# A change to a kernel

A Trainium2 kernel in raw Bass. Each change is traced through the code before it is run; then its result is given, and at the end why.

## The inputs

The reference program's inputs, by name, type and shape:

~~~text
L0_attn_x: float32 [8, 1024, 256]
L0_attn_ln_w: float32 [256]
L0_attn_ln_b: float32 [256]
L0_attn_in_proj_w: float32 [256, 1312]
L0_attn_conv_w: float32 [768, 4]
L0_attn_conv_b: float32 [768]
L0_attn_dt_bias: float32 [32]
L0_attn_A_log: float32 [32]
L0_attn_D_skip: float32 [32]
L0_attn_rms_w: float32 [512]
L0_attn_out_proj_w: float32 [512, 256]
L0_attn_mlp_w1: float32 [256, 1024]
L0_attn_mlp_b1: float32 [1024]
L0_attn_mlp_w2: float32 [1024, 256]
L0_attn_mlp_b2: float32 [256]
L0_ffn_w1_w: float32 [1024, 256]
L0_ffn_w1_s: float32 [1024]
L0_ffn_w2_w: float32 [1024, 256]
L0_ffn_w2_s: float32 [1024]
L0_ffn_h1_w: float32 [1024, 1024]
L0_ffn_h1_s: float32 [1024]
L0_ffn_h2_w: float32 [1024, 1024]
L0_ffn_h2_s: float32 [1024]
L0_ffn_w3_w: float32 [256, 1024]
L0_ffn_w3_s: float32 [256]
L0_c: float32 [8, 256]
L0_wmod: float32 [256, 1536]
~~~

## The kernel

This version passes the check below. Parts that the changes do not touch are left out, as marked.

~~~python
from contextlib import ExitStack
import concourse.bass as bass
from concourse import mybir
ALU = mybir.AluOpType
ACT = mybir.ActivationFunctionType
AX = mybir.AxisListType
F32 = mybir.dt.float32
F32R = mybir.dt.float32r
BF16 = mybir.dt.bfloat16
I32 = mybir.dt.int32
P = 128
B, L, D = 8, 1024, 256
HALF = 512
NU = L // HALF
NC = HALF // P
KD = D // P
NH, HD, DS = 32, 16, 128
DI = NH * HD
QI = DI // P
HQ = P // HD
XM = (DI + 2 * DS) // P
CONV = DI + 2 * DS
TAPS = 4
# ... lines 24 to 27 left out
NG = NH // G4
# ... lines 29 to 31 left out
def start(eng, counts):
    for count in counts:
        for s in count.sems:
            eng.sem_inc(s, START)
class Handover:
    def __init__(self, sem, name, keys, slots, fills=1, uses=1, both=True):
        self.full_sems = [sem(f"{name}_full{i}") for i in range(slots)]
        self.free_sems = [sem(f"{name}_free{i}") for i in range(slots)] if both else None
        self.place = {k: (i % slots, i // slots) for i, k in enumerate(keys)}
        self.rounds = [len(range(i, len(keys), slots)) for i in range(slots)]
        self.fills, self.uses = fills, uses
        self.sems = self.full_sems + (self.free_sems or [])
    def slot(self, key):
        return self.place[key][0]
    def full(self, key):
        return self.full_sems[self.slot(key)]
    def free(self, key):
        return self.free_sems[self.slot(key)]
    def turn(self, b, key):
        s, n = self.place[key]
        return b * self.rounds[s] + n
    def filled(self, b, key):
        return (self.turn(b, key) + 1) * self.fills + START
    def filled_before(self, b, key):
        return self.turn(b, key) * self.fills + START
    def used(self, b, key):
        return (self.turn(b, key) + 1) * self.uses + START
    def used_before(self, b, key):
        return self.turn(b, key) * self.uses + START
class Count:
    def __init__(self, sem, name, per):
        self.sem, self.per = sem(name), per
        self.sems = [self.sem]
    def at(self, b, n):
        return b * self.per + n + START
# ... lines 67 to 76 left out
def ffn_bank_order():
    for u in range(NU):
        for m in range(KF):
            yield (u, "a", m)
            yield (u, "g", m)
        yield from ((u, "h1", m) for m in range(KF))
        yield from ((u, "h2", m) for m in range(KF))
        yield from ((u, "o", j) for j in range(NC // 2))
BLOCKS = B * NU
CHUNKS = BLOCKS * NC
SPAN = NC * NG
# ... lines 88 to 141 stand in the diff
            if n == DT_AT:
# ... lines 143 to 153 stand in the diff
def build(nc, x, ln_w, ln_b, w_in, conv_w, conv_b, dt_bias, a_log, d_skip, rms_w, w_out, m1, b1, m2,
          b2, w1, s1, w2, s2, h1, sh1, h2, sh2, w3, s3, cT, wmod, out):
    top = ExitStack()
    with top:
        def sem(name):
            return top.enter_context(nc.semaphore(name))
        def keep(name, shape, dt=F32):
            return top.enter_context(nc.sbuf_tensor(name, shape, dt))
# ... lines 162 to 170 left out
        ident = keep("ident", [P, P])
        ones = keep("ones", [P, P])
# ... lines 173 to 178 left out
        with ExitStack() as mlp_weights:
            def shared(name, shape, dt=F32):
                return mlp_weights.enter_context(nc.sbuf_tensor(name, shape, dt))
# ... lines 182 to 199 left out
def mixer(nc, ctx, sem, g):
    ident, ones, neg_half = g["ident"], g["ones"], g["neg_half"]
    mod_d, o1_d = g["mod_d"], g["o1_d"]
    s_fill, s_const = g["s_fill"], g["s_const"]
    lnw, lnb, b1c, b2r = (g[n] for n in ("lnw", "lnb", "b1c", "b2r"))
    def sb(name, shape, dt=F32):
        return ctx.enter_context(nc.sbuf_tensor(name, shape, dt))
# ... lines 207 to 212 left out
    dtb = sb("dtb", [P, 1])
    nega = sb("nega", [P, 1])
    dsk = sb("dsk", [P, QI])
    tri = sb("tri", [P, P])
    pick = sb("pick", [96, QI, P], BF16)
    cleft = [sb(f"cleft{j}", [LEFT, NC, P], BF16) for j in range(2)]
    cright = [sb(f"cright{j}", [LEFT, NH, P], BF16) for j in range(2)]
    state = sb("state", [P, DI])
    cin = sb("cin", [P, XM, TAPS - 1 + HALF])
# ... lines 222 to 231 stand in the diff
    c_yread = Count(sem, "yin_read", 0)
    c_yused = Count(sem, "addends_used", 0)
    c_yg = Count(sem, "y_gated", 0)
    c_yh = Count(sem, "y_hi_made", 0)
    c_yl = Count(sem, "y_lo_made", 0)
# ... lines 237 to 257 left out
    with ExitStack() as own:
        def tmp(name, shape, dt=F32):
            return own.enter_context(nc.sbuf_tensor(name, shape, dt))
# ... lines 261 to 267 left out
        mp = own.enter_context(nc.psum_tensor("mp", [B, 3, 512], F32))
# ... lines 269 to 300 left out
        def _(act):
# ... lines 302 to 318 left out
            nc.scalar.activation(nega[:], nega[:], ACT.Exp).then_inc(s_a, 1)
        @block.tensor
        def _(pe):
            pe.wait_ge(s_silu, 1)
            for j in range(3):
                for k in range(KD):
                    mm = pe.matmul(mp[:, j, :], ct[:, k, :], wm[:, k, j * 512:(j + 1) * 512],
                                   start=(k == 0), stop=(k == KD - 1))
            mm.then_inc(s_mod, 1)
        @block.vector
        def _(dve):
            dve.memset(ones[:], 1.0).then_inc(s_const, 1)
# ... lines 331 to 338 left out
            for j in (1, 4):
                dve.tensor_scalar(mod[:, j * D:(j + 1) * D], mod_p[:, j * D:(j + 1) * D], 1.0, None,
                                  ALU.add).then_inc(s_modrow, 1)
            for i, j in enumerate((2, 5)):
                gp = mod_p[:, j * D:(j + 1) * D]
                dve.tensor_scalar(ga_a[:, 0, :], gp, 0.0, 2.0, ALU.is_ge, ALU.mult).then_inc(s_small, 1)
                dve.tensor_scalar(ga_a[:, 1, :], gp, -1.0, None, ALU.mult).then_inc(s_small, 1)
# ... lines 346 to 351 left out
                dve.tensor_tensor(mod[:, j * D:(j + 1) * D], ga_a[:, 0, :], ga_a[:, 1, :],
                                  ALU.mult).then_inc(s_modrow, 1)
# ... lines 354 to 356 left out
            for i, (_, halves, k, n) in enumerate(splits):
                dve.wait_ge(s_stage, 16 * (i + 1))
                w = stage[:, 0:k * n].rearrange("p (k n) -> p k n", k=k)
                if i == 1:
                    dve.wait_ge(s_vec, 16)
                    for q in range(k):
                        last = dve.tensor_scalar(w[:, q, :], w[:, q, :], rmsw[:, q:q + 1], None, ALU.mult)
                    last.then_inc(s_const, 1)
# ... lines 365 to 369 left out
        def _(pool):
# ... lines 371 to 373 left out
            for j in range(2):
                pool.memset(cleft[j][:], 1.0)
                last = pool.memset(cright[j][:], 0.0)
            last.then_inc(s_fill, 1)
# ... lines 378 to 383 left out
            for j in range(3):
# ... lines 385 to 387 left out
                for r in range(2):
                    v = cright[r][0:96, :, :]
                    last = pool.affine_select(out=v, in_=v, compare_op=ALU.not_equal, fill=-1.0,
                                              base=-NH * j, pattern=[[-1, NH], [0, P]], channel_multiplier=1)
                last.then_inc(s_fill, 1)
                pool.wait_ge(s_fill, 3 + j)
            for j in range(2):
# ... lines 395 to 398 left out
                last = pool.affine_select(out=v, in_=v, compare_op=ALU.is_ge, fill=NEVER,
                                          base=(LEFT - 96 - 4) * STRIP, pattern=[[0, NH], [1, P]],
                                          channel_multiplier=-STRIP)
            last.then_inc(s_fill, 1)
# ... lines 403 to 416 left out
    drelu = sb("drelu", [P, P])
# ... lines 418 to 427 left out
    wv = sb("wv", [P, P])
    cend = sb("cend", [P, 1])
    dend = sb("dend", [P, P])
    dtw = [sb(f"dtw{r}", [P, 2, NC, NH]) for r in range(2)]
    dec = [sb(f"dec{r}", [P, NC, NH]) for r in range(2)]
    xw = [sb(f"xw{j}", [P, DI]) for j in range(2)]
    bt = [sb(f"bt{j}", [P, P]) for j in range(2)]
    gm = [sb(f"gm{j}", [P, P]) for j in range(2)]
    mh = [sb(f"mh{j}", [P, G4, P]) for j in range(MH)]
# ... lines 437 to 444 left out
    rms = sb("rms", [P, 1])
    o1 = sb("o1", [P, NC, D])
# ... lines 447 to 462 stand in the diff
                released(eng, ("yoff", q))
        def tokens(q):
# ... lines 465 to 468 left out
        def _(sp):
            def load(j):
                if j % NU == 0:
                    sp.dma_start(shsc[:], mod_d[j // NU, 0:2 * D].rearrange("(j d) -> j d", d=D)
                                 .partition_broadcast(P)).then_inc(h_shsc.full(j // NU), 16)
                sp.dma_start(xs[:], g["x"][j // NU, rows_of(j), :].rearrange("(c p) d -> p c d", p=P))\
# ... lines 475 to 481 stand in the diff
                        .then_inc(h_right.full(q), 16)
# ... lines 483 to 491 stand in the diff
                                     parts[j % 2][NH * c:NH * (c + 1), r, :]).then_inc(h_left.full(j), 16)
            load(0)
            for j in range(2):
                sp.wait_ge(c_norm.sem, c_norm.at(0, j + 1))
                load(j + 1)
                if j == 0:
                    decay_left(0)
                    decay_right(0)
# ... lines 500 to 512 stand in the diff
                    sp.wait_ge(c_norm.sem, c_norm.at(0, i + 3))
                    load(i + 3)
# ... lines 515 to 524 left out
            sp.wait_ge(c_stored.sem, c_stored.at(0, 16 * BLOCKS))
            sp.wait_ge(s_copy, 80 * B)
        @block.tensor
        def _(pe):
            def product(o, left, right, first=True, last=True):
                for n, (a, c) in enumerate(((0, 0), (0, 1), (1, 0))):
# ... lines 531 to 548 stand in the diff
                    released(pe, ("bt", q))
                    if q >= 2:
                        pe.wait_ge(c_yread.sem, c_yread.at(0, q - 1))
                pe.wait_ge(h_mh.full(key), h_mh.filled(0, key))
                for j in range(G4):
                    h = G4 * i + j
                    row = HD * 2 * (h % HQ // 2)
                    mm = pe.matmul(yin[q % 2][row:row + 2 * HD, h // HQ, :],
                                   xpad[q % 2][:, h // 2, h % 2, :, :].rearrange("s w d -> s (w d)"),
                                   mh[h_mh.slot(key)][:, j, :], start=(h % 2 == 0), stop=(h % 2 == 1),
                                   tile_position=(0, row))
                mm.then_inc(h_mh.free(key), 1)
            def state_decay(q):
                key = ("ec", q)
                o = fresh(key)
# ... lines 564 to 570 stand in the diff
                o = fresh(key)
                for f in range(QI):
                    product(o[:, 0:D], [y[:, f, :] for y in (yh, yl)], [w[:, f, :] for w in wout],
                            f == 0, f == QI - 1)
# ... lines 575 to 581 stand in the diff
                o = fresh(key)
# ... lines 583 to 594 stand in the diff
                key = ("xT", q)
# ... lines 596 to 607 stand in the diff
                    pe.wait_ge(c_norm.sem, c_norm.at(0, j + 1))
# ... lines 609 to 615 stand in the diff
                o = fresh(key)
                for c in range(NC):
# ... lines 618 to 624 stand in the diff
                for k in range(KD):
                    if m == QI:
# ... lines 627 to 641 stand in the diff
                if has_chunk(q):
# ... lines 643 to 660 stand in the diff
                    if n == DT_AT:
                        steps(j)
                    if n in CONV_AT:
                        in_proj(j, QI + CONV_AT.index(n))
                    if n == DTW_AT:
                        weights_by_token(j)
                    if n in Z_AT:
                        in_proj(j, Z_AT.index(n))
# ... lines 669 to 692 stand in the diff
                key = ("in", j, QI + m)
                made(act, key)
                if m == 0:
                    act.wait_ge(c_tail.sem, c_tail.at(0, j))
                    if j >= 2:
# ... lines 698 to 710 stand in the diff
                act.wait_ge(c_conv.sem, c_conv.at(0, XM * (j + 1)))
                nc.scalar.activation(xc[j % 2][:], xc[j % 2][:], ACT.Silu).then_inc(c_xc.sem, 1)
            def weights(j):
                act.wait_ge(c_cum.sem, c_cum.at(0, j + 1))
                nc.scalar.activation(cend[:], cum[:, P - 1:P], ACT.Exp)
                nc.scalar.activation(wexp[:], cum[:], ACT.Exp, bias=cum[:, P - 1:P], scale=-1.0)\
                    .then_inc(c_wexp.sem, 1)
            def state_decay(q):
                key = ("ec", q)
                made(act, key)
# ... lines 721 to 727 stand in the diff
                    made(act, ("op", q - 1))
                nc.scalar.activation(yh[:], yg[:], ACT.Copy).then_inc(c_yh.sem, 1)
                nc.scalar.activation(ysq[:], yg[:], ACT.Square).then_inc(c_ysq.sem, 1)
            for S in range(FIRST, LAST):
                q, i = divmod(S, NG)
# ... lines 733 to 741 stand in the diff
                        affine(j, AFFINE_AT.index(n))
                    if n == SOFTPLUS_AT:
                        softplus(j)
                    if n in EVAC_AT:
                        conv_in(j, EVAC_AT.index(n))
                    if n == WEXP_AT:
                        weights(j)
                    if n in Z_EVAC_AT:
# ... lines 750 to 753 left out
        def _(pool):
# ... lines 755 to 757 left out
            def rms_power(q):
                pool.wait_ge(c_mean.sem, c_mean.at(0, q + 1))
                pool.tensor_tensor(rms[:], ms[:], neg_half[:, 0:1], ALU.pow).then_inc(c_rms.sem, 1)
            def gated(q):
                added(pool, q)
                if q:
                    pool.wait_ge(c_ysq.sem, c_ysq.at(0, q))
                if has_off(q):
                    pool.tensor_tensor(yg[:], yin_s[:], yoff_s[:], ALU.add).then_inc(c_yused.sem, 1)
                else:
                    pool.sem_inc(s_fill, 1)
                    pool.tensor_copy(yg[:], yin_s[:]).then_inc(c_yused.sem, 1)
# ... lines 770 to 772 left out
                pool.tensor_tensor(yg[:], yg[:], sz[q // NC % 2][:, :, tokens(q)], ALU.mult).then_inc(c_yg.sem, 1)
            def y_low(q):
                pool.wait_ge(c_yh.sem, c_yh.at(0, q + 1))
                pool.tensor_tensor(yl[:], yg[:], yh[:].bitcast(F32), ALU.subtract).then_inc(c_yl.sem, 1)
            power(1)
            power(2)
            for S in range(FIRST, LAST):
                q, i = divmod(S, NG)
# ... lines 781 to 792 stand in the diff
            def mark(ins):
                ins.then_inc(own_dve.sem, 1)
# ... lines 795 to 797 left out
            def statistics(src):
                for c in range(NC):
                    last = dve.bn_stats(stats[:, c, :], src[:, c, :])
# ... lines 801 to 803 left out
                for c in range(NC):
                    last = dve.bn_aggr(mv[:, c, :], stats[:, c, :])
                mark(last)
                settled()
                dve.tensor_scalar(var[:], mv[:, :, 1], EPS, None, ALU.add).then_inc(c_stat.sem, 1)
            def normalise(dst, src, turn):
                dve.wait_ge(c_rstd.sem, c_rstd.at(0, turn))
                for c in range(NC):
                    last = dve.tensor_scalar(dst[:, c, :], src[:, c, :], mv[:, c, 0:1], rstd[:, c:c + 1],
                                             ALU.subtract, ALU.mult)
                return last
            def layer_norms(j, part):
                r = res[j % 3]
                if part == 0:
                    dve.wait_ge(h_x.full(j), h_x.filled(0, j))
# ... lines 819 to 821 left out
                elif part == 2:
                    if j % NU == 0:
                        dve.wait_ge(h_shsc.full(j // NU), h_shsc.filled(0, j // NU))
# ... lines 825 to 877 left out
            def weights(j):
                dve.wait_ge(c_wexp.sem, c_wexp.at(0, j + 1))
                dve.tensor_scalar(dend[:], ident[:], cend[:], None, ALU.mult)
                dve.tensor_tensor(wv[:], wexp[:], dtv[:], ALU.mult).then_inc(c_wv.sem, 1)
# ... lines 882 to 896 left out
            def keep_tail(j):
                dve.wait_ge(c_conv.sem, c_conv.at(0, XM * (j + 1)))
                tail = cin[:, :, 0:TAPS - 1]
                if j % NU < NU - 1:
                    dve.tensor_copy(tail, cin[:, :, HALF:]).then_inc(c_tail.sem, 1)
                else:
                    dve.memset(tail, 0.0).then_inc(c_tail.sem, 1)
            def weights_by_token(j):
# ... lines 905 to 916 stand in the diff
                key = ("xT", q)
                made(dve, key)
                xt = tile(key)[:].rearrange("s (h d) -> s h d", d=HD)
                for w in range(2):
                    dve.tensor_tensor(xpad[s][:, :, w, w, :], xt.rearrange("s (h w) d -> s h w d", w=2)[:, :, w, :],
# ... lines 922 to 937 stand in the diff
                                         op0=ALU.min, op1=ALU.mult).then_inc(h_mh.full(key), 1)
            def addends(q):
                last = (q, NG - 1)
                dve.wait_ge(h_mh.free(last), h_mh.used(0, last))
                if q:
                    dve.wait_ge(c_yused.sem, c_yused.at(0, q))
                for f in range(QI):
                    ins = dve.scalar_tensor_tensor(out=yin_s[:, f, :], in0=xc[q // NC % 2][:, f, tokens(q)],
                                                   scalar=dsk[:, f:f + 1], in1=yin[q % 2][:, f, :],
                                                   op0=ALU.mult, op1=ALU.add)
                ins.then_inc(c_yread.sem, 1)
                if has_off(q):
                    key = ("yoff", q)
                    made(dve, key)
# ... lines 952 to 958 stand in the diff
                dve.tensor_scalar(ms[:], tile(key)[:, D:D + 1], 1.0 / DI, EPS, ALU.mult, ALU.add)\
                    .then_inc(c_mean.sem, 1)
            def residual(q):
                j, c, key = q // NC, q % NC, ("op", q)
                if c == 0 and j:
                    dve.wait_ge(c_stored.sem, c_stored.at(0, 16 * j))
# ... lines 965 to 976 stand in the diff
                    released(dve, ("st", q - 1))
# ... lines 978 to 984 stand in the diff
                q, i = divmod(S, NG)
# ... lines 986 to 999 stand in the diff
                    if 0 <= n - CHAIN_FROM < CHAIN // CHAIN_PER:
                        for step in range(CHAIN_PER):
                            chain(j, CHAIN_PER * (n - CHAIN_FROM) + step)
                    if n == WV_AT:
                        weights(j)
                    if 0 <= n - TAPS_FROM < XM * (TAPS - 1):
                        tap(j, *divmod(n - TAPS_FROM, TAPS - 1))
                    if n == TAIL_AT:
                        keep_tail(j)
                    if n == DTW_READ_AT:
# ... lines 1010 to 1017 stand in the diff
EARLY = KF - 2
# ... lines 1019 to 1024 left out
def mlp(nc, ctx, sem, g):
    ident, ones, neg_half = g["ident"], g["ones"], g["neg_half"]
    mod_d, o1_d, x1_d, s_const = g["mod_d"], g["o1_d"], g["x1_d"], g["s_const"]
    lnw, lnb, b1c, b2r = (g[n] for n in ("lnw", "lnb", "b1c", "b2r"))
    ws, inexact = g["ws"], g["inexact"]
    def sb(name, shape, dt=F32):
        return ctx.enter_context(nc.sbuf_tensor(name, shape, dt))
# ... lines 1032 to 1052 left out
    tiles = Handover(sem, "mtile", [(n, m) for n in blocks for m in range(KF)], 3)
    fronts = Handover(sem, "mfront", [(n, k) for n in blocks for k in range(KD)], 1)
    sums = [Handover(sem, f"msum{c}", list(blocks), 1) for c in range(NC)]
    h_o = Handover(sem, "mo1", list(blocks), 2, fills=16, both=False)
    h_x = Handover(sem, "mx", list(blocks), 2, fills=16, uses=16)
    h_gate = Handover(sem, "mgate", list(range(B)), 2, fills=16, both=False)
# ... lines 1059 to 1080 left out
    with ExitStack() as own:
        tile = [own.enter_context(nc.psum_tensor(f"mtile{j}", [P, HALF], F32)) for j in range(3)]
        front = own.enter_context(nc.psum_tensor("mfront", [P, HALF], F32))
        acc = [own.enter_context(nc.psum_tensor(f"macc{c}", [P, 512], F32)) for c in range(NC)]
        block = own.enter_context(nc.Block())
        @block.sync
        def _(sp):
            start(sp, counts)
            def load(n):
                b, s = n // NU, n % 2
                if n >= 2:
                    sp.wait_ge(h_x.free(n), h_x.used_before(0, n))
# ... lines 1093 to 1117 left out
            for n in blocks[-2:]:
                sp.wait_ge(h_x.free(n), h_x.used(0, n))
            sp.wait_ge(s_vec, 80)
        @block.tensor
        def _(pe):
            def transposes(n, k):
                pe.wait_ge(c_norm.sem, c_norm.at(0, n + 1))
                pe.wait_ge(fronts.free((n, k)), fronts.used_before(0, (n, k)))
                for c in range(NC):
                    mm = pe.transpose(front[:, c * P:(c + 1) * P], nrm[:, c, k * P:(k + 1) * P], ident[:])
                mm.then_inc(fronts.full((n, k)), 1)
            def product(o, left, right, first, last):
                for t, (i, j) in enumerate(((0, 0), (0, 1), (1, 0))):
                    mm = pe.matmul(o, left[i], right[j], start=(first and t == 0), stop=(last and t == 2))
# ... lines 1132 to 1134 left out
            for n in blocks:
                for m in range(KF):
                    key = (n, m)
                    pe.wait_ge(tiles.free(key), tiles.used_before(0, key))
                    for k in range(KD):
# ... lines 1140 to 1143 left out
                        mm = product(tile[tiles.slot(key)][:], [w[:, k, m * P:(m + 1) * P] for w in wm1],
                                     [a[:, k, :] for a in (ah, al)], k == 0, k == KD - 1)
                    mm.then_inc(tiles.full(key), 1)
                if n + 1 < MLP_BLOCKS:
                    transposes(n + 1, 0)
                for ks in (range(EARLY), range(EARLY, KF)):
                    for c in range(NC):
                        if n == 0 and ks[0] == 0 and c == 0:
                            pe.wait_ge(s_m2, 32)
                        if ks[0] == 0:
                            pe.wait_ge(sums[c].free(n), sums[c].used_before(0, n))
# ... lines 1155 to 1159 left out
                        if ks[-1] == KF - 1:
                            mm.then_inc(sums[c].full(n), 1)
# ... lines 1162 to 1165 left out
            pe.wait_ge(fronts.free((key, 1)), fronts.used(0, (key, 1)))
            pe.matmul(front[0:1, 0:1], total[:], ones[:, 0:1], start=True, stop=True).then_inc(s_sum, 1)
        @block.scalar
        def _(act):
            def affine(n, k):
                key = (n, k)
                act.wait_ge(fronts.full(key), fronts.filled(0, key))
# ... lines 1173 to 1177 left out
            for n in blocks:
                for m in range(KF):
                    key, j = (n, m), KF * n + m
                    act.wait_ge(tiles.full(key), tiles.filled(0, key))
# ... lines 1182 to 1281 left out
FFN_BANKS = 6
def feed_forward(nc, ctx, sem, g):
    ident, ones, neg_half = g["ident"], g["ones"], g["neg_half"]
    mod_d, x1_d = g["mod_d"], g["x1_d"]
    s_fill, s_const = g["s_fill"], g["s_const"]
    def sb(name, shape, dt=F32):
        return ctx.enter_context(nc.sbuf_tensor(name, shape, dt))
# ... lines 1289 to 1300 left out
    banks = Handover(sem, "fbank", list(ffn_bank_order()), FFN_BANKS)
# ... lines 1302 to 1325 left out
    with ExitStack() as own:
        bank = [own.enter_context(nc.psum_tensor(f"fbank{j}", [P, 512], F32)) for j in range(FFN_BANKS)]
        front = [own.enter_context(nc.psum_tensor(f"front{j}", [P, 512], F32)) for j in range(KD)]
# ... lines 1329 to 1561 left out
~~~

## The check

Each version is built for the chip and then run in the instruction-level simulator with its race detector on. The run must end, and the outputs must be finite and agree with the reference within bounds. A version can fail by a data race, a semaphore race, a deadlock, NaN or inf, wrong values, a read of memory that it has not written, or a refusal by the build. The simulator fills memory that was never written with NaN and refuses most reads of bytes that still belong to an earlier tile.

## Change 1, to the kernel above

~~~diff
--- before.py
+++ after.py
@@ -88,54 +88,45 @@
 STRIP = 32
 LEFT = 99 + P // STRIP - 1
 NEVER = -30000.0
-LAG = 4
-MH = 6
+LAG = 5
+MH = 7
 FIRST = -SPAN
-LAST = (CHUNKS + 1) * NG + 5
+LAST = (CHUNKS + 2) * NG
 NT_AT = (0, 1)
 AFFINE_AT = (1, 2)
-AL_AT = (2, 3)
+AL_AT = (0, 1)
 DT_AT = 3
 SOFTPLUS_AT = 4
-CHAIN_FROM = 5
+CHAIN_FROM = 1
 CHAIN_PER = 2
 CHAIN = SERIES + 13
-CONV_AT = (6, 8, 10, 12, 14, 16)
-EVAC_AT = (7, 9, 11, 13, 15, 17)
-TAPS_FROM = 8
+CONV_AT = (5, 7, 9, 11, 13, 15)
+EVAC_AT = (6, 8, 10, 12, 14, 16)
+TAPS_FROM = 4
 WEXP_AT = 15
-WV_AT = 16
-DTW_AT = 18
-DTW_READ_AT = 19
-Z_AT = (20, 21, 23, 24)
-Z_EVAC_AT = (21, 22, 24, 25)
-SILU_AT = 27
-TAIL_AT = 26
-LN_AT = (22, 24, 25, 26, 27, 29)
-LN_POW_AT = (23, 28)
+WV_AT = 12
+DTW_AT = 19
+DTW_READ_AT = 16
+Z_AT = (17, 19, 21, 23)
+Z_EVAC_AT = (18, 20, 22, 24)
+SILU_AT = 26
+TAIL_AT = 22
+LN_AT = (18, 20, 21, 22, 24, 26)
+LN_POW_AT = (19, 25)
 def has_off(q):
     return 0 <= q < CHUNKS and q % (NU * NC) > 0
 def has_state(q):
     return 0 <= q < CHUNKS and q % (NU * NC) < NU * NC - 1
 def has_chunk(q):
     return 0 <= q < CHUNKS
-def mixer_bank_order():
+def act_bank_order():
     for S in range(FIRST, LAST):
         q, i = divmod(S, NG)
         n, j = S % SPAN, S // SPAN + 1
-        if i == 2:
-            if has_off(q - 1):
-                yield ("ec", q - 1)
-            if has_chunk(q - 2):
-                yield ("op", q - 2)
-        if i == 4:
-            if has_off(q - 1):
-                yield ("yoff", q - 1)
-            if has_state(q - 1):
-                yield ("st", q - 1)
-        if i == 6 and has_chunk(q + 1):
-            yield ("xT", q + 1)
-            yield ("bt", q + 1)
+        if has_chunk(q):
+            yield ("eb", q, i)
+        if i == 1 and has_off(q - 1):
+            yield ("ec", q - 1)
         if j < BLOCKS:
             if n in NT_AT:
                 yield ("nT", j, NT_AT.index(n))
@@ -143,11 +134,25 @@
                 yield ("dt", j)
             if n in CONV_AT:
                 yield ("in", j, QI + CONV_AT.index(n))
-            if n == DTW_AT:
-                yield ("dtw", j)
-                yield ("dec", j)
             if n in Z_AT:
                 yield ("in", j, Z_AT.index(n))
+def dve_bank_order():
+    for S in range(FIRST, LAST):
+        q, i = divmod(S, NG)
+        n, j = S % SPAN, S // SPAN + 1
+        if i == 1 and has_off(q - 1):
+            yield ("yoff", q - 1)
+        if i == 2 and has_state(q - 1):
+            yield ("st", q - 1)
+        if i == 5 and has_chunk(q + 1):
+            yield ("xT", q + 1)
+        if i == 6 and has_chunk(q + 1):
+            yield ("bt", q + 1)
+        if i == 7 and has_chunk(q - 2):
+            yield ("op", q - 2)
+        if j < BLOCKS and n == DTW_AT:
+            yield ("dtw", j)
+            yield ("dec", j)
 FFN_SHAPES = ((KD, FF), (KD, FF), (KF, FF), (KF, FF), (KF, D))
 def after_block(b, u):
     return (b, u + 1) if u < NU - 1 else (b + 1, 0)
@@ -222,10 +227,10 @@
     xpad = [sb(f"xpad{j}", [P, NH // 2, 2, 2, HD]) for j in range(2)]
     blocks, chunks = range(BLOCKS), range(CHUNKS)
     groups = [(q, i) for q in chunks for i in range(NG)]
-    banks = Handover(sem, "bank", list(mixer_bank_order()), 4)
+    banks = Handover(sem, "bank", list(dve_bank_order()), 3)
+    ebanks = Handover(sem, "ebank", list(act_bank_order()), 3)
     h_x = Handover(sem, "x", list(blocks), 1, fills=16, both=False)
     h_shsc = Handover(sem, "shsc", list(range(B)), 1, fills=16, both=False)
-    h_eb = Handover(sem, "ebank", groups, 2)
     h_mh = Handover(sem, "mh", groups, MH)
     h_left = Handover(sem, "cleft", list(blocks), 2, fills=16 * 3 * NC, both=False)
     h_right = Handover(sem, "cright", list(chunks), 2, fills=48, both=False)
@@ -447,16 +452,22 @@
     sz = [sb(f"sz{r}", [P, QI, HALF]) for r in range(2)]
     xc = [sb(f"xc{r}", [P, XM, HALF]) for r in range(2)]
     with ExitStack() as own:
-        bank = [own.enter_context(nc.psum_tensor(f"bank{j}", [P, 512], F32)) for j in range(4)]
-        eb = [own.enter_context(nc.psum_tensor(f"eb{j}", [P, 512], F32)) for j in range(2)]
+        bank = [own.enter_context(nc.psum_tensor(f"bank{j}", [P, 512], F32)) for j in range(3)]
+        ebank = [own.enter_context(nc.psum_tensor(f"ebank{j}", [P, 512], F32)) for j in range(3)]
         yin = [own.enter_context(nc.psum_tensor(f"yin{j}", [P, QI, P], F32)) for j in range(2)]
         block = own.enter_context(nc.Block())
+        def ring(key):
+            return banks if key in banks.place else ebanks
         def tile(key):
-            return bank[banks.slot(key)]
+            return (bank if key in banks.place else ebank)[ring(key).slot(key)]
+        def full(key):
+            return ring(key).full(key)
+        def free(key):
+            return ring(key).free(key)
         def made(eng, key):
-            eng.wait_ge(banks.full(key), banks.filled(0, key))
+            eng.wait_ge(full(key), ring(key).filled(0, key))
         def released(eng, key):
-            eng.wait_ge(banks.free(key), banks.used(0, key))
+            eng.wait_ge(free(key), ring(key).used(0, key))
         def added(eng, q):
             eng.wait_ge(c_yread.sem, c_yread.at(0, q + 1))
             if has_off(q):
@@ -475,7 +486,7 @@
                     .then_inc(h_x.full(j), 16)
             def decay_right(q):
                 if q >= 2:
-                    sp.wait_ge(h_eb.full((q - 2, NG - 1)), h_eb.filled(0, (q - 2, NG - 1)))
+                    made(sp, ("eb", q - 2, NG - 1))
                 for j in range(3):
                     sp.dma_start(cright[q % 2][96 + j:97 + j, :, :],
                                  parts[q // NC % 2][NH * (q % NC):NH * (q % NC) + NH, j, :])\
@@ -483,9 +494,7 @@
             def decay_left(j):
                 sp.wait_ge(c_cum.sem, c_cum.at(0, j + 1))
                 if j >= 2:
-                    sp.wait_ge(h_eb.full((NC * j - NC - 1, NG - 1)), h_eb.filled(0, (NC * j - NC - 1, NG - 1)))
-                    last = ("ec", NC * j - NC - 1)
-                    sp.wait_ge(banks.full(last), banks.filled(0, last))
+                    made(sp, ("ec", NC * j - NC - 1))
                 for c in range(NC):
                     for r in range(3):
                         sp.dma_start(cleft[j % 2][NH * r:NH * (r + 1), c, :],
@@ -500,13 +509,13 @@
             for i in blocks:
                 decay_right(NC * i + 1)
                 decay_right(NC * i + 2)
+                if i + 1 < BLOCKS:
+                    decay_left(i + 1)
+                decay_right(NC * i + 3)
                 if i:
                     released(sp, ("op", NC * i - 1))
                     sp.dma_start(o1_d[(i - 1) // NU, rows_of(i - 1), :].rearrange("(c p) d -> p c d", p=P), o1[:])\
                         .then_inc(c_stored.sem, 16)
-                if i + 1 < BLOCKS:
-                    decay_left(i + 1)
-                decay_right(NC * i + 3)
                 if i + 1 < BLOCKS:
                     decay_right(NC * i + 4)
                 if i + 3 < BLOCKS:
@@ -531,18 +540,17 @@
                     mm = pe.matmul(o, left[a], right[c], start=(first and n == 0), stop=(last and n == 2))
                 return mm
             def fresh(key):
-                pe.wait_ge(banks.free(key), banks.used_before(0, key))
+                pe.wait_ge(free(key), ring(key).used_before(0, key))
                 return tile(key)
             def decay(q, i):
-                key = (q, i)
+                key = ("eb", q, i)
                 if i == 0:
                     pe.wait_ge(h_right.full(q), h_right.filled(0, q))
                     if q % NC == 0:
                         pe.wait_ge(h_left.full(q // NC), h_left.filled(0, q // NC))
-                pe.wait_ge(h_eb.free(key), h_eb.used_before(0, key))
-                pe.matmul(eb[h_eb.slot(key)][:], cleft[q // NC % 2][:, q % NC, :],
+                pe.matmul(fresh(key)[:], cleft[q // NC % 2][:, q % NC, :],
                           cright[q % 2][:, G4 * i:G4 * (i + 1), :].rearrange("k h t -> k (h t)"),
-                          start=True, stop=True).then_inc(h_eb.full(key), 1)
+                          start=True, stop=True).then_inc(full(key), 1)
             def intra(q, i):
                 key = (q, i)
                 if i == 0:
@@ -564,7 +572,7 @@
                 for f in range(QI):
                     mm = pe.matmul(o[:, f * P:(f + 1) * P], pick[:, f, :], cleft[q // NC % 2][0:96, q % NC, :],
                                    start=True, stop=True)
-                mm.then_inc(banks.full(key), 1)
+                mm.then_inc(full(key), 1)
             def project(q):
                 key = ("op", q)
                 pe.wait_ge(c_yl.sem, c_yl.at(0, q + 1))
@@ -575,7 +583,7 @@
                 pe.wait_ge(c_ysq.sem, c_ysq.at(0, q + 1))
                 for f in range(QI):
                     mm = pe.matmul(o[:, D:D + 1], ysq[:, f, :], ones[:, 0:1], start=(f == 0), stop=(f == QI - 1))
-                mm.then_inc(banks.full(key), 1)
+                mm.then_inc(full(key), 1)
             def from_state(q):
                 key = ("yoff", q)
                 released(pe, ("st", q - 1))
@@ -583,12 +591,12 @@
                 for f in range(QI):
                     mm = pe.matmul(o[:, f * P:(f + 1) * P], state[:, f * P:(f + 1) * P],
                                    xc[q // NC % 2][:, QI + 1, tokens(q)], start=True, stop=True)
-                mm.then_inc(banks.full(key), 1)
+                mm.then_inc(full(key), 1)
             def to_state(q):
                 key = ("st", q)
                 pe.matmul(fresh(key)[:], bt[q % 2][:], xw[q % 2][:], start=True, stop=True)\
-                    .then_inc(banks.full(key), 1)
-            def by_token(q):
+                    .then_inc(full(key), 1)
+            def x_by_token(q):
                 x_ = xc[q // NC % 2]
                 if q % NC == 0:
                     pe.wait_ge(c_xc.sem, c_xc.at(0, q // NC + 1))
@@ -596,12 +604,14 @@
                 o = fresh(key)
                 for f in range(QI):
                     mm = pe.transpose(o[:, f * P:(f + 1) * P], x_[:, f, tokens(q)], ident[:])
-                mm.then_inc(banks.full(key), 1)
+                mm.then_inc(full(key), 1)
+            def b_by_token(q):
+                x_ = xc[q // NC % 2]
                 key = ("bt", q)
                 o = fresh(key)
                 pe.transpose(o[:, 0:P], x_[:, QI, tokens(q)], ident[:])
                 pe.matmul(o[:, P:2 * P], x_[:, QI, tokens(q)], x_[:, QI + 1, tokens(q)], start=True, stop=True)\
-                    .then_inc(banks.full(key), 1)
+                    .then_inc(full(key), 1)
             def transposes(j, k):
                 key = ("nT", j, k)
                 if k == 0:
@@ -609,7 +619,7 @@
                 o = fresh(key)
                 for c in range(NC):
                     mm = pe.transpose(o[:, c * P:(c + 1) * P], nrm[:, c, k * P:(k + 1) * P], ident[:])
-                mm.then_inc(banks.full(key), 1)
+                mm.then_inc(full(key), 1)
             def steps(j):
                 key = ("dt", j)
                 released(pe, ("nT", j, 1))
@@ -618,7 +628,7 @@
                     for k in range(KD):
                         mm = pe.matmul(o[NH * c:NH * c + NH, 0:P], wdt[:, k, :], af[:, k, c * P:(c + 1) * P],
                                        start=(k == 0), stop=(k == KD - 1), tile_position=(0, NH * c))
-                mm.then_inc(banks.full(key), 1)
+                mm.then_inc(full(key), 1)
             def in_proj(j, m):
                 key = ("in", j, m)
                 o = fresh(key)
@@ -627,15 +637,15 @@
                         pe.wait_ge(c_al.sem, c_al.at(0, KD * j + k + 1))
                     mm = product(o[:], [w[:, k, m * P:(m + 1) * P] for w in win], [a[:, k, :] for a in (ah, al)],
                                  k == 0, k == KD - 1)
-                mm.then_inc(banks.full(key), 1)
+                mm.then_inc(full(key), 1)
             def weights_by_token(j):
                 pe.wait_ge(c_wv.sem, c_wv.at(0, j + 1))
                 key = ("dtw", j)
                 o = fresh(key)
                 pe.transpose(o[:, 0:P], dtv[:], ident[:])
-                pe.transpose(o[:, P:2 * P], wv[:], ident[:]).then_inc(banks.full(key), 1)
+                pe.transpose(o[:, P:2 * P], wv[:], ident[:]).then_inc(full(key), 1)
                 key = ("dec", j)
-                pe.matmul(fresh(key)[:, 0:P], ones[:], dend[:], start=True, stop=True).then_inc(banks.full(key), 1)
+                pe.matmul(fresh(key)[:, 0:P], ones[:], dend[:], start=True, stop=True).then_inc(full(key), 1)
             for S in range(FIRST, LAST):
                 q, i = divmod(S, NG)
                 n, j = S % SPAN, S // SPAN + 1
@@ -643,18 +653,17 @@
                     decay(q, i)
                 if has_chunk((S - LAG) // NG):
                     intra(*divmod(S - LAG, NG))
-                if i == 2:
-                    if has_off(q - 1):
-                        state_decay(q - 1)
-                    if has_chunk(q - 2):
-                        project(q - 2)
-                if i == 4:
-                    if has_off(q - 1):
-                        from_state(q - 1)
-                    if has_state(q - 1):
-                        to_state(q - 1)
+                if i == 1 and has_off(q - 1):
+                    state_decay(q - 1)
+                    from_state(q - 1)
+                if i == 2 and has_state(q - 1):
+                    to_state(q - 1)
+                if i == 5 and has_chunk(q + 1):
+                    x_by_token(q + 1)
                 if i == 6 and has_chunk(q + 1):
-                    by_token(q + 1)
+                    b_by_token(q + 1)
+                if i == 7 and has_chunk(q - 2):
+                    project(q - 2)
                 if j < BLOCKS:
                     if n in NT_AT:
                         transposes(j, NT_AT.index(n))
@@ -669,24 +678,24 @@
         @block.scalar
         def _(act):
             def exponent(q, i):
-                key = (q, i)
-                act.wait_ge(h_eb.full(key), h_eb.filled(0, key))
-                act.wait_ge(h_mh.free(key), h_mh.used_before(0, key))
-                nc.scalar.activation(mh[h_mh.slot(key)][:].rearrange("s h t -> s (h t)"), eb[h_eb.slot(key)][:],
-                                     ACT.Exp).then_inc(h_eb.free(key), 1)
+                key = ("eb", q, i)
+                made(act, key)
+                act.wait_ge(h_mh.free((q, i)), h_mh.used_before(0, (q, i)))
+                nc.scalar.activation(mh[h_mh.slot((q, i))][:].rearrange("s h t -> s (h t)"), tile(key)[:],
+                                     ACT.Exp).then_inc(free(key), 1)
             def affine(j, k):
                 key = ("nT", j, k)
                 made(act, key)
                 nc.scalar.activation(af[:, k, :], tile(key)[:], ACT.Identity, bias=lnb[:, k:k + 1],
                                      scale=lnw[:, k:k + 1])
                 nc.scalar.activation(ah[:, k, :], tile(key)[:], ACT.Identity, bias=lnb[:, k:k + 1],
-                                     scale=lnw[:, k:k + 1]).then_inc(banks.free(key), 1)
+                                     scale=lnw[:, k:k + 1]).then_inc(free(key), 1)
             def softplus(j):
                 key = ("dt", j)
                 made(act, key)
                 v = tile(key)[:, 0:P]
                 nc.scalar.activation(dabs[:], v, ACT.Abs, bias=dtb[:]).then_inc(c_dabs.sem, 1)
-                nc.scalar.activation(drelu[:], v, ACT.Relu, bias=dtb[:]).then_inc(banks.free(key), 1)
+                nc.scalar.activation(drelu[:], v, ACT.Relu, bias=dtb[:]).then_inc(free(key), 1)
                 act.wait_ge(c_dabs.sem, c_dabs.at(0, j + 1))
                 nc.scalar.activation(dexp[:], dabs[:], ACT.Exp, scale=-1.0).then_inc(c_dexp.sem, 1)
             def conv_in(j, m):
@@ -698,13 +707,13 @@
                         added(act, NC * (j - 1) - 1)
                 nc.scalar.activation(xc[j % 2][:, m, :], tile(key)[:], ACT.Identity, bias=cb[:, m:m + 1],
                                      scale=cw[:, m, TAPS - 1:TAPS])
-                nc.scalar.activation(cin[:, m, TAPS - 1:], tile(key)[:], ACT.Copy).then_inc(banks.free(key), 1)
+                nc.scalar.activation(cin[:, m, TAPS - 1:], tile(key)[:], ACT.Copy).then_inc(free(key), 1)
             def keep_z(j, m):
                 key = ("in", j, m)
                 made(act, key)
                 if m == 0 and j >= 2:
                     act.wait_ge(c_yg.sem, c_yg.at(0, NC * (j - 1)))
-                nc.scalar.activation(sz[j % 2][:, m, :], tile(key)[:], ACT.Copy).then_inc(banks.free(key), 1)
+                nc.scalar.activation(sz[j % 2][:, m, :], tile(key)[:], ACT.Copy).then_inc(free(key), 1)
             def gates(j):
                 released(act, ("in", j, QI - 1))
                 nc.scalar.activation(sz[j % 2][:], sz[j % 2][:], ACT.Silu)
@@ -721,7 +730,7 @@
                 if q >= 2:
                     added(act, q - 2)
                 nc.scalar.activation(ecs[q % 2][:].rearrange("p f t -> p (f t)"), tile(key)[:], ACT.Exp)\
-                    .then_inc(banks.free(key), 1)
+                    .then_inc(free(key), 1)
             def y_out(q):
                 act.wait_ge(c_yg.sem, c_yg.at(0, q + 1))
                 if q:
@@ -733,9 +742,9 @@
                 n, j = S % SPAN, S // SPAN + 1
                 if has_chunk(q):
                     exponent(q, i)
-                if i == 0 and has_chunk(q - 2):
+                if i == 1 and has_chunk(q - 2):
                     y_out(q - 2)
-                if i == 3 and has_off(q - 1):
+                if i == 2 and has_off(q - 1):
                     state_decay(q - 1)
                 if j < BLOCKS:
                     if n in AFFINE_AT:
@@ -781,12 +790,12 @@
                 n, j = S % SPAN, S // SPAN + 1
                 if i == 0 and has_chunk(q - 2):
                     y_low(q - 2)
-                if i == 3 and has_chunk(q - 2):
-                    rms_power(q - 2)
                 if j + 1 < BLOCKS and n in LN_POW_AT:
                     power(2 * (j + 1) + LN_POW_AT.index(n) + 1)
-                if i == 5 and has_chunk(q - 1):
+                if i == 2 and has_chunk(q - 1):
                     gated(q - 1)
+                if i == 5 and has_chunk(q - 2):
+                    rms_power(q - 2)
         @block.vector
         def _(dve):
             taken = [0]
@@ -905,12 +914,12 @@
                 key = ("dtw", j)
                 made(dve, key)
                 dve.tensor_copy(dtw[j % 2][:].rearrange("s w c h -> s (w c h)"), tile(key)[:, 0:2 * P])\
-                    .then_inc(banks.free(key), 1)
+                    .then_inc(free(key), 1)
                 key = ("dec", j)
                 made(dve, key)
                 dve.tensor_copy(dec[j % 2][:].rearrange("n c h -> n (c h)"), tile(key)[:, 0:P])\
-                    .then_inc(banks.free(key), 1)
-            def by_token(q):
+                    .then_inc(free(key), 1)
+            def x_by_token(q):
                 c, s, w_ = q % NC, q % 2, dtw[q // NC % 2]
                 if c == 0:
                     released(dve, ("dtw", q // NC))
@@ -922,16 +931,17 @@
                                       w_[:, 0, c, w::2].unsqueeze(2).to_broadcast([P, NH // 2, HD]), ALU.mult)
                 dve.tensor_tensor(xw[s][:].rearrange("s (h d) -> s h d", d=HD), xt,
                                   w_[:, 1, c, :].unsqueeze(2).to_broadcast([P, NH, HD]), ALU.mult)\
-                    .then_inc(banks.free(key), 1)
-                key = ("bt", q)
+                    .then_inc(free(key), 1)
+            def b_by_token(q):
+                s, key = q % 2, ("bt", q)
                 made(dve, key)
                 dve.tensor_copy(bt[s][:], tile(key)[:, 0:P])
-                dve.tensor_tensor(gm[s][:], tile(key)[:, P:2 * P], tri[:], ALU.mult).then_inc(banks.free(key), 1)
+                dve.tensor_tensor(gm[s][:], tile(key)[:, P:2 * P], tri[:], ALU.mult).then_inc(free(key), 1)
             def masked(q, i):
                 key = (q, i)
                 if i == 0:
                     released(dve, ("bt", q))
-                dve.wait_ge(h_eb.free(key), h_eb.used(0, key))
+                released(dve, ("eb", q, i))
                 m_ = mh[h_mh.slot(key)]
                 dve.scalar_tensor_tensor(out=m_[:], in0=m_[:], scalar=1.0,
                                          in1=gm[q % 2][:].unsqueeze(1).to_broadcast([P, G4, P]),
@@ -952,7 +962,7 @@
                     released(dve, ("ec", q))
                     dve.tensor_tensor(yoff_s[:].rearrange("p f t -> p (f t)"), tile(key)[:],
                                       ecs[q % 2][:].rearrange("p f t -> p (f t)"), ALU.mult)\
-                        .then_inc(banks.free(key), 1)
+                        .then_inc(free(key), 1)
             def square_mean(q):
                 key = ("op", q)
                 made(dve, key)
@@ -965,12 +975,12 @@
                 dve.wait_ge(c_rms.sem, c_rms.at(0, q + 1))
                 dve.scalar_tensor_tensor(out=o1[:, c, :], in0=tile(key)[:, 0:D], scalar=rms[:],
                                          in1=res[j % 3][:, c, :], op0=ALU.mult, op1=ALU.add)\
-                    .then_inc(banks.free(key), 1)
+                    .then_inc(free(key), 1)
             def new_state(q):
                 key = ("st", q)
                 made(dve, key)
                 if not has_off(q):
-                    dve.tensor_copy(state[:], tile(key)[:]).then_inc(banks.free(key), 1)
+                    dve.tensor_copy(state[:], tile(key)[:]).then_inc(free(key), 1)
                 else:
                     s3 = state[:].rearrange("n (h d) -> n h d", d=HD)
                     released(dve, ("dec", q // NC))
@@ -978,7 +988,7 @@
                     mark(dve.tensor_tensor(s3, s3, dec[q // NC % 2][:, q % NC, :].unsqueeze(2)
                                            .to_broadcast([P, NH, HD]), ALU.mult))
                     settled()
-                    dve.tensor_tensor(state[:], state[:], tile(key)[:], ALU.add).then_inc(banks.free(key), 1)
+                    dve.tensor_tensor(state[:], state[:], tile(key)[:], ALU.add).then_inc(free(key), 1)
             for part in range(6):
                 layer_norms(0, part)
             for S in range(FIRST, LAST):
@@ -986,14 +996,18 @@
                 n, j = S % SPAN, S // SPAN + 1
                 if has_chunk(q):
                     masked(q, i)
-                if i == 3 and has_chunk(q - 2):
+                if i == 0 and has_state(q - 1):
+                    new_state(q - 1)
+                if i == 1 and has_chunk(q - 1):
+                    addends(q - 1)
+                if i == 3 and has_chunk(q + 1):
+                    x_by_token(q + 1)
+                if i == 4 and has_chunk(q + 1):
+                    b_by_token(q + 1)
+                if i == 5 and has_chunk(q - 2):
                     square_mean(q - 2)
-                if i == 4 and has_chunk(q - 2):
+                if i == 6 and has_chunk(q - 2):
                     residual(q - 2)
-                if i == 5 and has_chunk(q - 1):
-                    addends(q - 1)
-                if i == 6 and has_state(q - 1):
-                    new_state(q - 1)
                 if j < BLOCKS:
                     if n in AL_AT:
                         low(j, AL_AT.index(n))
@@ -1010,8 +1024,6 @@
                         weights_by_token(j)
                 if j + 1 < BLOCKS and n in LN_AT:
                     layer_norms(j + 1, LN_AT.index(n))
-                if i == 7 and has_chunk(q + 1):
-                    by_token(q + 1)
 MLP_BLOCKS = B * NU
 MLP_HF = 3
 PIECE = 512
~~~

### Trace

1. Diff in order.
- LAG 4→5, MH 6→7, LAST extended. The n-labels (AL, CHAIN, CONV, EVAC, TAPS, WV, DTW, Z, SILU, TAIL, LN) move.
- `mixer_bank_order` splits into `act_bank_order` (eb, ec, nT, dt, in) and `dve_bank_order` (yoff, st, xT, bt, op, dtw, dec).
- `banks` goes from 4 slots to 3. `ebanks` with 3 slots replaces `h_eb` with 2. PSUM tensors: 3 bank, 3 ebank, 2 yin.
- `tile`, `full`, `free`, `made` and `released` pick the ring by key.
- SP: `decay_right` and `decay_left` wait through the ring. `decay_left(i+1)` and `decay_right(NC*i+3)` move ahead of the o1 store.
- PE: decay uses `fresh`. state_decay and from_state go to i=1, to_state to i=2, x_by_token to 5, b_by_token to 6, project to 7.
- ACT: y_out at i=1, state_decay at i=2. Pool: gated at 2, rms_power at 5.
- DVE: new_state at 0, addends at 1, x_by_token at 3, b_by_token at 4, square_mean at 5, residual at 6.

2. Sizes. The line defining G4 is left out, but `cright[..., G4*i:G4*(i+1), :]` fills a [P,512] tile from rows of 128, so G4=4, NG=8 and SPAN=32. PSUM: 3+3+2 banks = 8, with each yin at 4·128 fp32 = 2 KiB. The Trainium skill's PSUM page gives 8 banks of 2 KiB per partition, so this fits exactly. MH+1 adds 2 KiB of SBUF per partition; the total cannot be formed here.

3. Does the ring order match PE's issue order? For the ACT ring at one S: decay (eb), then ec at i=1, then nT, dt, in. PE runs decay, intra (no ring), state_decay, then the n-events in the same order. For the DVE ring: yoff, st, xT, bt, op, then dtw and dec. PE runs from_state, to_state, x, b, project, then `weights_by_token`. The orders agree, so slots and turns are consistent.

4. DVE labels now run ahead of PE labels. new_state(q-1) at DVE (q,0) needs st from PE (q,2). Before that point PE runs intra(q-1,5) at (q,2), which needs masked(q-1,5), already done. st(q-1) needs the slot of a tile released in the previous q. This closes through `released(dve, ("eb", q, i))` in `masked`, which asks nothing later of DVE.

5. addends(q-1) at DVE (q,1) begins with `dve.wait_ge(h_mh.free(last), h_mh.used(0, last))`, where last=(q-1,7). PE increments that in intra(q-1,7), at S = 8(q-1)+7+5 = 8q+4, so at (q,4). Thus PE must pass (q,1), (q,2) and (q,3) without needing anything DVE does in or after addends(q-1). Does it?

6. At (q,1): from_state fills yoff. At (q,2): to_state. At (q,3): usually only decay and intra(q-1,6). When n=19, however, q%4=2 and i=3, and PE runs `weights_by_token(j)`, taking two tiles of the DVE ring. Which tiles held those slots before?

7. The DVE ring by hand from FIRST=-32.
- S=-13 (n=19, j=0): dtw0 index 0, dec0 index 1.
- q=-1: xT0 index 2, bt0 index 3.
- q=0: xT1 index 4, bt1 index 5. op(-2) does not exist, and yoff(-1) and st(-1) do not exist.
- q=1: yoff(0) is absent since has_off(0) is false. st0 index 6, xT2 index 7, bt2 index 8. op(-1) is absent.
- q=2: yoff1 index 9 at S=17, st1 index 10 at S=18, dtw1 index 11 and dec1 index 12 at S=19 (j=19//32+1=1, below BLOCKS=16).
With 3 slots, dtw1 is in slot 2 behind bt2 (index 8). dec1 is in slot 0 with turn 4, behind indices 0, 3, 6, 9 = dtw0, bt0, st0, yoff1.

8. PE at S=19: `fresh(("dtw",1))` waits for bt2, released by DVE b_by_token(2) at (1,4). That closes. c_wv for j=1 comes from DVE label 12, which needs wexp from ACT label 15. ACT there needs eb(1,7) and mh slot release by intra(1,0) at PE S=13, none of which needs DVE beyond label 12. That closes too.

9. Then `fresh(key)` for ("dec",1) waits `banks.free` ≥ 4+START. Three of those four increments come from dtw0, bt0 and st0; the fourth can only come from the release of yoff1. Its sole release is in addends(1): `...ecs..., ALU.mult).then_inc(free(key), 1)`. It sits after the wait on h_mh.free((1,7)) in the same in-order DVE stream.

10. Can h_mh.free((1,7)) be met already? The key is index 15, slot 15%7=1, turn 2, so it needs 3 uses+START. Slot 1 holds indices 1, 8, 15, so the third increment is intra(1,7) itself. PE issues it at S=20. At S=19 PE has only issued intra for S-5=14, that is (1,6). Program order puts intra(1,7) after the dec wait.

11. The cycle: PE (S=19, dec1) waits for the yoff1 release by DVE. DVE (S=17, addends(1)) waits for intra(1,7), which PE issues at S=20. There is no other incrementer on either semaphore, and no timing choice breaks it. With the old LAG 4, intra(1,7) would sit at S=19 ahead of `weights_by_token`; LAG 5 moves it past, and the 3-slot ring puts dec behind yoff.

12. Remaining places, briefly. In SP's order, `decay_left(i+1)` waits c_cum and ec(4i-1), which are earlier work. xT(q+1) at (q,5) and bt(q+1) at (q,6) come after addends can finish. chain at DVE label 1 waits on softplus at ACT label 4, fed by PE label 3. For block 1 that is S=3, before any yoff, and no dec is taken there. `decay_left` no longer waits for the last eb explicitly, but ec(q-1) is filled on PE after eb(q,0) and (q,1), and the skill says matmuls complete in program order, so the older read is covered. New state against from_state: `new_state(q)` waits for st(q), which PE fills after from_state(q).

13. Weighing: the cycle at S=19 is certain on every schedule and is met in the second block. No ordering gap was found before it, though several tap, chain and low waits are not printed. The forecast is that PE and DVE wait on each other for ever.

Verdict before the run: it deadlocks (chance of passing: 3 in 100).

### Result

The version deadlocked.

~~~text
DeadlockException: Deadlock detected!
simulate(): machine quiescent with 42 timeline(s) still parked — deadlock:
  core 0 I-11522: parked on SemWait { wait: SyncWait { sync_type: semaphore, id: 134, ant_name: Some("yin_read"), wait_mode: sem_ge_imm, wait_value: Some(3), wait_reg: None }, receive_overhead_ns: 8 }
  core 0 I-1224: parked on SemWait { wait: SyncWait { sync_type: semaphore, id: 105, ant_name: Some("bank_free0"), wait_mode: sem_ge_imm, wait_value: Some(5), wait_reg: None }, receive_overhead_ns: 29 }
  core 0 I-12543: parked on SemWait { wait: SyncWait { sync_type: semaphore, id: 102, ant_name: Some("bank_full0"), wait_mode: sem_ge_imm, wait_value: Some(6), wait_reg: None }, receive_overhead_ns: 7 }
~~~

## Trying a fix

Step 9 found the PE side: START is 1, and `bank_free0` at 5 is PE at dec1, held by yoff1. `bank_full0` at 6 is turn 4 of slot 0, so DVE waits for dec1 itself: `DTW_READ_AT = 16` puts it in `weights_by_token(1)` at S=16, one label before `addends(1)` at S=17, the only release of yoff1. `yin_read` at 3 waits for that same `addends(1)`. The message prints 3 of 42 waits. Step 11's cycle lies behind this one: `addends(1)` needs intra(1,7), which LAG 5 puts at PE S=20, after `DTW_AT = 19`. A repair must let addends run before DVE reads dec, and PE issue intra(1,7) before dec. Moving the two labels does both and keeps the three-slot rings and LAG.

~~~diff
--- before.py
+++ after.py
@@ -106,6 +106,6 @@
 WEXP_AT = 15
 WV_AT = 12
-DTW_AT = 19
-DTW_READ_AT = 16
+DTW_AT = 20
+DTW_READ_AT = 17
 Z_AT = (17, 19, 21, 23)
 Z_EVAC_AT = (18, 20, 22, 24)
~~~

PE at n=20 issues intra(1,7) before dtw and dec; DVE at n=17 runs addends, releases yoff1, then reads both. The ring order stays yoff, st, dtw, dec, xT, bt, op, so xT follows st, bt follows dtw and op follows dec, each released in time. The same spacing holds at q%4=2 in every block. No space is added. The remaining risk is a race or stall in unprinted chain, tap or norm waits that the deadlock hid. Chance of passing: 84 in 100.

The patched version failed with a data race.

~~~text
RaceCondition: Single-core race (core 0)
WRITE(yg) without proper synchronization with prior op READ(yg) which is Pool instruction #35, but this WRITE is only synchronized with Pool instructions through #34.
Prior Instruction I-11519 :  PL TensorTensor wait:S[y_hi_made]>=2 out=[dt.float32r@yl_set:[[512, 128], [1, 512]]] in=[dt.float32@yg_set:[[512, 128], [1, 512]], dt.float32@yh_set:[[512, 128], [1, 512]]] op=AluOpType.subtract  update:S[y_lo_made]++1
Current Instruction I-11523 :  PL TensorTensor wait:S[y_squared]>=2 out=[dt.float32@yg_set:[[512, 128], [1, 512]]] in=[dt.float32@yin_s_set:[[512, 128], [1, 512]], dt.float32@yoff_s_set:[[512, 128], [1, 512]]] op=AluOpType.add  update:S[addends_used]++1
~~~

### A second try, on top of the first

The first fault is gone: the run gets past dec1 to Pool's `gated(1)`, and a race that the deadlock hid now shows. The prior instruction is `y_low(0)`, which reads yg and raises `y_lo_made`; the current one is the add of `gated(1)`, which writes yg. Its wait for `y_squared` at 2 covers ACT's reads of yg, not Pool's own. Before the change, `rms_power(q - 2)` at i=3 stood between them: its `c_mean` wait comes from DVE after `project`, which waits for `c_yl`. The change puts gated at i=2 and rms_power at i=5, so that order is lost. The repair needs `gated(q)` to wait for q increments of `c_yl`, all by earlier Pool instructions. Swapping the two calls back would undo the new schedule. The other printed yg, yl, yh and rms uses keep their waits.

~~~diff
--- before.py
+++ after.py
@@ -772,4 +772,5 @@
                 if q:
                     pool.wait_ge(c_ysq.sem, c_ysq.at(0, q))
+                    pool.wait_ge(c_yl.sem, c_yl.at(0, q))
                 if has_off(q):
                     pool.tensor_tensor(yg[:], yin_s[:], yoff_s[:], ALU.add).then_inc(c_yused.sem, 1)
~~~

`y_low(q-1)` is issued at Pool (q+1,0), before `gated(q)` at (q+1,2), so its increment always comes and no cycle can form. The wait covers exactly instruction #35 and its likes, in every chunk from q=1 on; chunk 0 has no earlier reader. No memory is added. What remains is another order that the moved labels dropped, in unprinted chain, tap or norm lines, or a later stall that neither run reached. Chance of passing: 81 in 100.

The patched version passed the check.

The passing run confirms both cures together; the patched version was not run on a chip. Each of the two labels moves one step later. "A repair must" is too strong: taking dec from a slot not held by yoff would serve. "every block" is false: dtw0 and dec0, at q=-2, are taken with no yoff before them. "The first fault is gone" and "gets past dec1" were unproven by the race message: it shows that `addends(1)` ran, but PE issues intra(1,7) before `weights_by_token`, so dec1 may not have been reached.

## Why change 1 failed

Each engine runs its stream in order, and a ring of 3 slots hands a tile out only after the third tile before it is released. So the consumer of dec may not wait for dec before it releases yoff. The rule comes from the code. In the first kernel, `DTW_AT = 18` took dec before that chunk's yoff (i == 4), from one 4-slot ring, so dec never queued behind it. A chip would hang too: no increment exists to break it (not run).

The second fault is one of order between two Pool instructions. By the race message, a write needs proper synchronization with the earlier read (a wait or an explicit drain) even when Pool issued both. Any increment ordered after that read would do; `c_yl` is raised by the reader itself. Both instructions cover the same 128 partitions, and by the Trainium skill's GPSIMD page a core starts the next instruction after its own share of the last, so the message alone does not show that a chip would give wrong values.

The trace in hindsight. Right outcome. Steps 7 to 9 decided it: dec1 in slot 0, turn 4, behind yoff1.

Step 11 is false in "DVE (S=17, addends(1)) waits for intra(1,7)": the vector stream stops at S=16, because `DTW_READ_AT = 16`. The trace never placed that read. Its blame on "LAG 5 moves it past" is false for this deadlock: with LAG 4, intra(1,7) would issue at S=19, yet the vector engine would still stand at S=16 before the yoff1 release.

Step 6 is false in "usually only decay and intra(q-1,6)": n=3 is `DT_AT` and n=11 is in `CONV_AT`, so of the four labels with i=3 only n=27 has no further product. Those products use the other ring, so the verdict does not change.

The vector stream reaches the wait of step 10, which closes a second cycle, only if the read comes after `addends(1)`. The patched version puts it there, so it needs `DTW_AT = 20` as well.

The trace named no second fault. Step 1 listed "gated at 2, rms_power at 5" without asking what the old order of the two protected; the run of the first try, with the labels moved and no `c_yl` wait, shows that race.

To carry over. When a ring of tiles is resized or its users are moved, find for each new tile the earlier tile in its slot, and check that its release needs nothing that comes after the new tile: an engine that consumes both must release the earlier one before it waits for the new one, and the release must not wait for work that the producer issues after the new tile. When calls are reordered, check also which waits in the moved calls ordered the others.
